# Column-halved hand-off of the second norm's output and the latent attention output from the vector engine to the PE transposes

A Trainium2 kernel in raw Bass, reviewed for correctness before it was run.

## The reference

~~~python
import numpy as np
import jax
import jax.numpy as jnp
def _softmax(x, axis=-1):
    return jax.nn.softmax(x, axis=axis)
def _gelu(x):
    return jax.nn.gelu(x, approximate=True)
def _silu(x):
    return jax.nn.silu(x)
def _sigmoid(x):
    return jax.nn.sigmoid(x)
def _layernorm(x, axis=-1, eps=1e-05):
    m = jnp.mean(x, axis=axis, keepdims=True)
    v = jnp.var(x, axis=axis, keepdims=True)
    return (x - m) / jnp.sqrt(v + eps)
def _scatter_add(tgt, idx, src, axis=0):
    return tgt.at[idx].add(src)
def _segment_sum(src, seg, n):
    return jax.ops.segment_sum(src, seg, n)
kernel_name = 'mk_perceiver_d1_seqx_r8_7be470'
def setup_inputs(seed: int=0):
    np.random.seed(seed)
    _w = jnp.asarray
    def _rec_inputs():
        import jax
        import jax.numpy as jnp
        _rk = jax.random.key(seed)
        x = -0.0005207 + 1.001 * jax.random.normal(jax.random.fold_in(_rk, 1), (32, 64, 256), jnp.float32)
        _lenS = 64 - jax.random.randint(jax.random.fold_in(_rk, 7), (32,), 0, max(1, 64 // 4) + 1, jnp.int32)
        _lenS2 = 1601 - jax.random.randint(jax.random.fold_in(_rk, 8), (32,), 0, max(1, 1601 // 4) + 1, jnp.int32)
        _ctx_2048P = jax.random.normal(jax.random.fold_in(_rk, 12), (32, 16, 256), jnp.float32)
        _ctx_2048c = jax.random.dirichlet(jax.random.fold_in(_rk, 512), 0.3 * jnp.ones((16,), jnp.float32), (32, 1601))
        _ctx_2048t = jnp.einsum('bsk,bkd->bsd', _ctx_2048c, _ctx_2048P)
        _ctx_2048t = _ctx_2048t * jax.lax.rsqrt(jnp.mean(jnp.square(_ctx_2048t)) + 1e-12) * 0.953939
        ctx_2048 = -5.72187e-05 + 0.999849 * (_ctx_2048t + 0.3 * jax.random.normal(jax.random.fold_in(_rk, 612), (32, 1601, 256), jnp.float32))
        _validS = jnp.arange(64)[None, :] < _lenS[:, None]
        _validS2 = jnp.arange(1601)[None, :] < _lenS2[:, None]
        _causal = jnp.tril(jnp.ones((64, 64), dtype=bool))
        mask_BxSx4224_bf0 = jnp.logical_not(jnp.ones((32, 64, 528), dtype=bool))
        return (x, ctx_2048, mask_BxSx4224_bf0)
    x, ctx_2048, mask_BxSx4224_bf0 = _rec_inputs()
    def _L0_xattn_setup():
        import jax, jax.numpy as jnp
        import numpy as np
        import math
        DIM = 256
        B, Q_LEN, KV_LEN = (8, 128, 512)
        key = jax.random.key(seed)
        ks = jax.random.split(key, 8)
        x = jax.random.normal(ks[0], (B, Q_LEN, DIM), dtype=jnp.float32)
        mask = jnp.zeros((B, Q_LEN, KV_LEN + Q_LEN), dtype=bool)
        k_cache = jax.random.normal(ks[1], (B, KV_LEN, DIM), dtype=jnp.float32)
        v_cache = jax.random.normal(ks[2], (B, KV_LEN, DIM), dtype=jnp.float32)
        scale = 1.0 / math.sqrt(DIM)
        wq = jax.random.normal(ks[3], (DIM, DIM), dtype=jnp.float32) * scale
        wk = jax.random.normal(ks[4], (DIM, DIM), dtype=jnp.float32) * scale
        wv = jax.random.normal(ks[5], (DIM, DIM), dtype=jnp.float32) * scale
        wo = jax.random.normal(ks[6], (DIM, DIM), dtype=jnp.float32) * scale
        return {'x': x, 'mask': mask, 'k_cache': k_cache, 'v_cache': v_cache, 'wq': wq, 'wk': wk, 'wv': wv, 'wo': wo}
    _L0_xattn_all = _L0_xattn_setup()
    _L0_xattn_in = {k: v for k, v in _L0_xattn_all.items() if k in ('wq', 'wk', 'wv', 'wo')}
    del _L0_xattn_all
    def _L0_attn_setup():
        import jax, jax.numpy as jnp
        import numpy as np
        D_MODEL = 256
        N_HEADS = 16
        HEAD_DIM = D_MODEL // N_HEADS
        D_LATENT = 64
        B = 2
        S = 256
        key = jax.random.key(seed)
        ks = jax.random.split(key, 7)
        sc = 0.02
        return {'x': jax.random.normal(ks[0], (B, S, D_MODEL), dtype=jnp.float32), 'W_q': jax.random.normal(ks[1], (D_MODEL, D_MODEL), dtype=jnp.float32) * sc, 'W_dkv': jax.random.normal(ks[2], (D_LATENT, D_MODEL), dtype=jnp.float32) * sc, 'W_uk': jax.random.normal(ks[3], (D_MODEL, D_LATENT), dtype=jnp.float32) * sc, 'W_uv': jax.random.normal(ks[4], (D_MODEL, D_LATENT), dtype=jnp.float32) * sc, 'W_o_w': jax.random.normal(ks[5], (D_MODEL, D_MODEL), dtype=jnp.float32) * sc, 'W_o_b': jax.random.normal(ks[6], (D_MODEL,), dtype=jnp.float32) * sc}
    _L0_attn_all = _L0_attn_setup()
    _L0_attn_in = {k: v for k, v in _L0_attn_all.items() if k in ('W_q', 'W_dkv', 'W_uk', 'W_uv', 'W_o_w', 'W_o_b')}
    del _L0_attn_all
    def _L0_ffn_setup():
        import jax, jax.numpy as jnp
        import numpy as np
        EPS = 1e-05
        def _quant_weight(w):
            scale = jnp.mean(jnp.abs(w)) + EPS
            wq = jnp.clip(jnp.round(w / scale), -1.0, 1.0)
            return (wq, scale)
        def _quant_act(x):
            s = jnp.max(jnp.abs(x), axis=-1, keepdims=True) / 127.0 + EPS
            xq = jnp.clip(jnp.round(x / s), -128.0, 127.0)
            return (xq, s)
        def _qlinear(x, w):
            wq, ws = _quant_weight(w)
            xq, xs = _quant_act(x)
            y = jnp.einsum('bsi,oi->bso', xq, wq)
            return y * xs * ws
        key = jax.random.key(seed)
        k1, k2, k3, k4 = jax.random.split(key, 4)
        H, I = (256, 1024)
        x = jax.random.normal(k1, (4, 512, H), dtype=jnp.float32)
        w_gate = jax.random.normal(k2, (I, H), dtype=jnp.float32) * (1.0 / np.sqrt(H))
        w_up = jax.random.normal(k3, (I, H), dtype=jnp.float32) * (1.0 / np.sqrt(H))
        w_down = jax.random.normal(k4, (H, I), dtype=jnp.float32) * (1.0 / np.sqrt(I))
        return {'x': x, 'w_gate': w_gate, 'w_up': w_up, 'w_down': w_down}
    _L0_ffn_all = _L0_ffn_setup()
    _L0_ffn_in = {k: v for k, v in _L0_ffn_all.items() if k in ('w_gate', 'w_up', 'w_down')}
    del _L0_ffn_all
    return {'x': x, 'ctx_2048': ctx_2048, 'mask_BxSx4224_bf0': mask_BxSx4224_bf0, 'L0_xattn_wq': _L0_xattn_in['wq'], 'L0_xattn_wk': _L0_xattn_in['wk'], 'L0_xattn_wv': _L0_xattn_in['wv'], 'L0_xattn_wo': _L0_xattn_in['wo'], 'L0_attn_W_q': _L0_attn_in['W_q'], 'L0_attn_W_dkv': _L0_attn_in['W_dkv'], 'L0_attn_W_uk': _L0_attn_in['W_uk'], 'L0_attn_W_uv': _L0_attn_in['W_uv'], 'L0_attn_W_o_w': _L0_attn_in['W_o_w'], 'L0_attn_W_o_b': _L0_attn_in['W_o_b'], 'L0_ffn_w_gate': _L0_ffn_in['w_gate'], 'L0_ffn_w_up': _L0_ffn_in['w_up'], 'L0_ffn_w_down': _L0_ffn_in['w_down']}
def reference(x, ctx_2048, mask_BxSx4224_bf0, L0_xattn_wq, L0_xattn_wk, L0_xattn_wv, L0_xattn_wo, L0_attn_W_q, L0_attn_W_dkv, L0_attn_W_uk, L0_attn_W_uv, L0_attn_W_o_w, L0_attn_W_o_b, L0_ffn_w_gate, L0_ffn_w_up, L0_ffn_w_down):
    import jax
    import jax.numpy as jnp
    def _L0_xattn_ref(x, mask, k_cache, v_cache, wq, wk, wv, wo):
        import jax, jax.numpy as jnp
        import numpy as np
        import math
        DIM = 256
        B, Q_LEN, KV_LEN = (8, 128, 512)
        q = jnp.einsum('bsd,ed->bse', x, wq)
        k_new = jnp.einsum('bsd,ed->bse', x, wk)
        v_new = jnp.einsum('bsd,ed->bse', x, wv)
        k = jnp.concatenate([k_cache, k_new], axis=1)
        v = jnp.concatenate([v_cache, v_new], axis=1)
        scale = 1.0 / math.sqrt(q.shape[-1])
        scores = jnp.einsum('bqd,bkd->bqk', q, k) * scale
        attn = jax.nn.softmax(scores, axis=-1)
        out = jnp.einsum('bqk,bkd->bqd', attn, v)
        return jnp.einsum('bqd,ed->bqe', out, wo)
    def _L0_attn_ref(x, W_q, W_dkv, W_uk, W_uv, W_o_w, W_o_b):
        import jax, jax.numpy as jnp
        import numpy as np
        D_MODEL = 256
        N_HEADS = 16
        HEAD_DIM = D_MODEL // N_HEADS
        D_LATENT = 64
        B = 2
        S = 256
        b, s, d = x.shape
        q = (x @ W_q.T).reshape(b, s, N_HEADS, HEAD_DIM).transpose(0, 2, 1, 3)
        c_kv = x @ W_dkv.T
        k = (c_kv @ W_uk.T).reshape(b, s, N_HEADS, HEAD_DIM).transpose(0, 2, 1, 3)
        v = (c_kv @ W_uv.T).reshape(b, s, N_HEADS, HEAD_DIM).transpose(0, 2, 1, 3)
        scores = jnp.einsum('bhqd,bhkd->bhqk', q, k)
        causal = jnp.arange(s)[:, None] < jnp.arange(s)[None, :]
        scores = jnp.where(causal, -jnp.inf, scores)
        attn = jax.nn.softmax(scores / np.sqrt(HEAD_DIM).astype(np.float32), axis=-1)
        ctx = jnp.einsum('bhqk,bhkd->bhqd', attn, v).transpose(0, 2, 1, 3).reshape(b, s, d)
        return ctx @ W_o_w.T + W_o_b
    def _L0_ffn_ref(x, w_gate, w_up, w_down):
        import jax, jax.numpy as jnp
        import numpy as np
        EPS = 1e-05
        def _quant_weight(w):
            scale = jnp.mean(jnp.abs(w)) + EPS
            wq = jnp.clip(jnp.round(w / scale), -1.0, 1.0)
            return (wq, scale)
        def _quant_act(x):
            s = jnp.max(jnp.abs(x), axis=-1, keepdims=True) / 127.0 + EPS
            xq = jnp.clip(jnp.round(x / s), -128.0, 127.0)
            return (xq, s)
        def _qlinear(x, w):
            wq, ws = _quant_weight(w)
            xq, xs = _quant_act(x)
            y = jnp.einsum('bsi,oi->bso', xq, wq)
            return y * xs * ws
        gate = jax.nn.silu(_qlinear(x, w_gate))
        up = _qlinear(x, w_up)
        return _qlinear(gate * up, w_down)
    x = x + _L0_xattn_ref(_layernorm(x, axis=-1), mask_BxSx4224_bf0, ctx_2048, ctx_2048, L0_xattn_wq, L0_xattn_wk, L0_xattn_wv, L0_xattn_wo)
    x = x + _L0_attn_ref(_layernorm(x, axis=-1), L0_attn_W_q, L0_attn_W_dkv, L0_attn_W_uk, L0_attn_W_uv, L0_attn_W_o_w, L0_attn_W_o_b)
    x = x + _L0_ffn_ref(_layernorm(x, axis=-1), L0_ffn_w_gate, L0_ffn_w_up, L0_ffn_w_down)
    return x
_drawn_inputs = setup_inputs
def setup_inputs(seed=0):
    import zlib
    import numpy as np
    out = dict(_drawn_inputs(seed))
    spreads = {}
    factors = {'L0_xattn_wk': 5.408,
     'L0_xattn_wv': 4.899,
     'L0_attn_W_q': 8.0,
     'L0_attn_W_dkv': 6.866,
     'L0_attn_W_uk': 8.0,
     'L0_attn_W_uv': 6.724,
     'L0_attn_W_o_w': 6.783,
     'L0_attn_W_o_b': 16.267}
    for name, (base, spread) in spreads.items():
        noise = np.random.default_rng([zlib.crc32(name.encode()), seed]).standard_normal(out[name].shape)
        drawn = base * np.exp(spread * noise) if base else spread * noise
        out[name] = jnp.asarray(drawn.astype(out[name].dtype))
    for name, factor in factors.items():
        out[name] = (out[name] * factor).astype(out[name].dtype)
    return out
~~~

## The kernel before

This version passed the check below.

Parts that the change does not touch are left out, as marked.

~~~python
from contextlib import ExitStack
import concourse.bass as bass
from concourse import mybir
ALU = mybir.AluOpType
ACT = mybir.ActivationFunctionType
AX = mybir.AxisListType
F32 = mybir.dt.float32
BF16 = mybir.dt.bfloat16
P = 128
HALF = 64
D = 256
DC = D // P
HEADS = 16
HD = D // HEADS
LATENT = 64
INNER = 1024
IC = INNER // P
BANK = 512
KV = 1601
FULL = KV // P
TAIL = KV - FULL * P
KEYS = KV + HALF
SPLIT = 1024
NEW = FULL + 1
EPS = 1e-5
QMAX = 127.0
MAGIC = 1.5 * 2.0 ** 23
HIDDEN = -1e30
NH = HEADS // DC
HP = HEADS // 2
HPW = 2 * (HD + 1)
def perceiver_kernel(nc, x, ctx_t, ctx_rows, ctx_tail, consts, wq, wk, wv, wo,
# ... lines 33 to 36 left out
    with ExitStack() as ctx:
        def sb(name, shape, dt=F32):
            return ctx.enter_context(nc.sbuf_tensor(name, shape, dt))
        def sem(name):
            return ctx.enter_context(nc.semaphore(name))
# ... lines 42 to 49 left out
        w_down_q = sb("w_down_q", [P, IC, D], BF16)
        consts_sb = sb("consts_sb", [P, P + HALF + NH + 2])
        ident = consts_sb[:, 0:P]
        hidden_one = consts_sb[:, P:P + HALF]
        head_rows = consts_sb[:, P + HALF:P + HALF + NH]
        own_rows = consts_sb[:, P + HALF + NH:]
        ident16 = sb("ident16", [P, P], BF16)
        hidden16 = sb("hidden16", [P, BANK // HALF, HALF], BF16)
# ... lines 58 to 68 left out
        x_res = sb("x_res", [P, D])
        xn1, xn2, xn3 = (sb(f"xn{n}", [P, D]) for n in (1, 2, 3))
        xn1_t, qk_t = sb("xn1_t", [P, DC, P]), sb("qk_t", [P, 2 * DC, P])
        q_t, k_t = qk_t[:, 0:DC, :], qk_t[:, DC:, :]
# ... lines 73 to 76 left out
        o1, o1_t = sb("o1", [P, D]), sb("o1_t", [P, DC, P])
        x1, x1b = sb("x1", [P, D]), sb("x1b", [P, D])
        xn2_t, q2_t = sb("xn2_t", [P, DC, P]), sb("q2_t", [P, DC, P])
        ckv_t = sb("ckv_t", [LATENT, P])
        k2_t = sb("k2_t", [P, P])
        k_heads = sb("k_heads", [P, DC, 2, NH, HALF])
        v_heads = sb("v_heads", [P, 2, HP, 2, HD + 1])
        smax = sb("smax", [P, HEADS])
        prob2 = sb("prob2", [P, HEADS, HALF])
        prob2_t = sb("prob2_t", [P, HP, P])
        sum2 = sb("sum2", [P, HEADS])
        o2, o2_t = sb("o2", [P, D]), sb("o2_t", [P, DC, P])
        x2 = sb("x2", [P, D])
        xq_round, xq = sb("xq_round", [P, D]), sb("xq", [P, D], BF16)
# ... lines 91 to 95 left out
        stats = [sb(f"stats{n}", [P, 6]) for n in range(3)]
        mean_var = [sb(f"mean_var{n}", [P, 2]) for n in range(3)]
        var_eps = [sb(f"var_eps{n}", [P, 1]) for n in range(3)]
        rstd = [sb(f"rstd{n}", [P, 1]) for n in range(3)]
        max_part, minus_max = sb("max_part", [P, 2]), sb("minus_max", [P, 1])
        sum_part, sum1, rsum1 = sb("sum_part", [P, 2]), sb("sum1", [P, 1]), sb("rsum1", [P, 1])
        xmax, xs, rxs = sb("xmax", [P, 1]), sb("xs", [P, 1]), sb("rxs", [P, 1])
        cg, ch, ch127 = sb("cg", [P, 1]), sb("ch", [P, 1]), sb("ch127", [P, 1])
        hmax, hs, rhs_, qh, sd = (sb(n, [P, 1]) for n in ("hmax", "hs", "rhs_", "qh", "sd"))
        S = ctx.enter_context(nc.psum_tensor("S", [P, 4 * BANK], F32))
        T = [ctx.enter_context(nc.psum_tensor(f"T{n}", [P, BANK], F32)) for n in range(2)]
        O = ctx.enter_context(nc.psum_tensor("O", [P, BANK], F32))
        M = ctx.enter_context(nc.psum_tensor("M", [P, BANK], F32))
        s = {n: sem(n) for n in (
            "consts_in", "cross_in", "weights_in", "gate_up_in", "down_in", "x_ln_in", "x_res_in", "wv_in", "y_out",
            "ctx_t_in0", "ctx_t_in1", "ctx_t_in2", "ctx_t_in3", "rows_in0", "rows_in1", "rows_in2", "rows_in3",
            "consts_made", "zeros_made", "wabs_made", "wsum_mm", "wscale_sum", "wscale_made", "wrecip_made",
            "wrounded", "wclipped", "wquant_made", "gscale_made",
            "xn1_t_mm", "qk_mm", "scores_lo_mm", "scores_mm", "v_mm", "prob_t_mm", "o1_mm",
            "o1_t_mm", "x1_mm", "xn2_t_mm", "q2_mm", "ckv_mm", "k2_lo_mm", "k2_hi_mm", "v2_mm", "scores2_mm",
            "prob2_t_mm", "o2_mm", "o2_t_mm", "x2_mm", "xq_t_mm", "gate_up_mm", "hq_t_mm", "down_mm",
            "stats_made0", "stats_made1", "stats_made2", "mean_made0", "mean_made1", "mean_made2",
            "var_made0", "var_made1", "var_made2", "rstd_made0", "rstd_made1", "rstd_made2",
            "xn1_made", "xn1_t_made", "qk_made", "v_made", "max_lo_made", "max_parts_made",
            "max_made", "exp_lo_done", "exp_done", "prob_new_made", "prob_t_half_made", "prob_t_made0", "prob_t_made1", "prob_t_made2", "prob_t_made3",
            "sum1_made", "rsum1_made", "o1_made", "o1_t_chunk_made", "o1_t_made", "x1_made", "x1b_made",
            "xn2_made", "xn2_t_chunk_made", "xn2_t_made", "q2_made", "ckv_made", "k2_t_made", "k_heads_lo", "k_heads_hi",
            "v_heads_made", "smax_made", "shifted", "exp2_done", "prob2_t_made0", "prob2_t_made1", "sum2_made", "o2_made",
            "o2_t_made", "x2_made",
            "xn3_made", "xmax_made", "xs_made", "rxs_made", "xq_rounded", "xq_made", "xq_t_made", "cg_made", "ch_made",
            "ch127_made", "tanh_made", "gated", "hidden_made", "hmax_made", "hs_made", "rhs_made",
            "qh_made", "sd_made", "h_rounded", "hq_made", "hq_t_made", "y_made",
            "h_half_rounded0", "h_half_rounded1", "hq_half_made", "hq_half_t_made0", "hq_half_t_made1")}
        def after(eng, name, value):
            if not (isinstance(value, int) and value <= 0):
                eng.wait_ge(s[name], value)
        def x2_of(j):
            return x1b if isinstance(j, int) and j == pairs - 1 else x2
        def alone(eng):
            eng.wait_ge(s["zeros_made"], 3)
        def run(eng, step):
            step(0, True, False, False, True)
            step(1, True, True, False, True)
            with eng.Fori(2, pairs - 1) as i:
                step(i, True, True, True, True)
            step(pairs - 1, True, True, True, False)
            step(pairs, False, True, True, False)
            step(pairs + 1, False, False, True, False)
        block = ctx.enter_context(nc.Block())
        @block.sync
        def _(sp):
# ... lines 147 to 163 left out
            sp.dma_start(consts_sb[:], consts).then_inc(s["consts_in"], 16)
            for dst, src in [(wq_sb, wq), (wk_sb, wk)]:
                sp.dma_start(dst[:], src).then_inc(s["cross_in"], 16)
            load_ctx_part(0, 0)
            sp.dma_start(wv_sb[:], wv).then_inc(s["wv_in"], 16)
# ... lines 169 to 172 left out
            sp.dma_start(x_res[:], x_pair[0]).then_inc(s["x_res_in"], 16)
            for dst, src in [(wo_sb, wo), (w_q_sb, w_q), (w_dkv_sb, w_dkv),
                             (w_uk_sb, w_uk), (w_uv_sb, w_uv), (w_o_sb, w_o),
                             (bias_sb, w_o_b.partition_broadcast(P))]:
                sp.dma_start(dst[:], src).then_inc(s["weights_in"], 16)
            after(sp, "scores_mm", 1)
            for n in (0, 1):
                load_ctx_part(1, n)
            for n, src in enumerate((w_gate, w_up)):
                sp.dma_start(w_raw[:, n, :], src).then_inc(s["gate_up_in"], 16)
            for n in (3, 2):
                load_ctx_part(1, n)
# ... lines 185 to 188 left out
                sp.dma_start(out_pair[j], y_sb[:]).then_inc(s["y_out"], 16)
            def step(i, current, before, oldest, coming):
                if coming and oldest:
                    load_x_ln(i + 1)
                if coming and before:
                    after(sp, "scores_mm", i + 1)
                    for n in (0, 1, 3, 2):
                        load_ctx_part(i + 1, n)
                if coming:
                    after(sp, "o1_mm", i + 1)
                    load_rows(i + 1)
                    after(sp, "x1_made", i + 1)
                    sp.dma_start(x_res[:], x_pair[i + 1]).then_inc(s["x_res_in"], 16)
                if oldest:
                    store(i - 2)
            run(sp, step)
            sp.wait_ge(s["y_out"], 16 * pairs)
        @block.tensor
        def _(pe):
            def half(b):
                return slice(HALF * b, HALF * b + HALF)
            def turn(dst, src, name):
                for c in range(DC):
                    mm = pe.transpose(dst[:, c * P:(c + 1) * P], src[:, c * P:(c + 1) * P], ident)
                mm.then_inc(s[name], 1)
            def project_t(dst, w, src_t, name):
                for e in range(DC):
                    for d in range(DC):
                        mm = pe.matmul(dst[:, e * P:(e + 1) * P], w[:, d, e * P:(e + 1) * P],
                                       src_t[:, d, :], start=(d == 0), stop=(d == DC - 1))
                if name is not None:
                    mm.then_inc(s[name], 1)
            def project(dst, src_t, w, name, second=None):
                for d in range(DC):
                    if d == 1 and second is not None:
                        after(pe, *second)
                    mm = pe.matmul(dst, src_t[:, d, :], w[:, d, :], start=(d == 0), stop=(d == DC - 1))
                mm.then_inc(s[name], 1)
            def cross_front_turn(i):
                after(pe, "xn1_made", i + 1)
                turn(T[1], xn1, "xn1_t_mm")
            def cross_queries(i):
                after(pe, "xn1_t_made", i + 1)
                project_t(M[:, 0:D], wq_sb, xn1_t, None)
            def cross_keys(i):
                project_t(M[:, D:2 * D], wk_sb, xn1_t, "qk_mm")
# ... lines 235 to 258 left out
            def turn_prob(i, g):
# ... lines 260 to 267 left out
                for c in range(4 * g, min(4 * g + 4, NEW + 1)):
                    dst = T[g % 2][:, (c % 4) * P:(c % 4 + 1) * P]
                    if c == NEW:
                        mm = pe.transpose(dst, prob_new[:], ident)
                    elif c == FULL:
                        mm = pe.transpose(dst[0:TAIL, :], prob[:, c * P:KV], ident)
                    else:
                        mm = pe.transpose(dst, prob[:, c * P:(c + 1) * P], ident)
                mm.then_inc(s["prob_t_mm"], 1)
            def cross_values(i, g):
# ... lines 278 to 281 left out
                for c in range(4 * g, min(4 * g + 4, FULL + 1)):
                    if c == 2:
                        after(pe, "prob_t_made0", i + 1)
                    for b in range(2):
                        if c < FULL:
                            pe.matmul(O[half(b), 0:D], prob_t[:, c, half(b)], rows_sb[b][:, c, :],
                                      start=(c == 0), stop=False, skip_group_check=True)
                        else:
                            pe.matmul(O[half(b), 0:D], prob_t[0:TAIL, c, half(b)], tail_sb[b][:],
                                      start=False, stop=False, skip_group_check=True)
                if g == 3:
                    pe.matmul(O[:, 0:D], prob_t[:, NEW, :], v_sb[:], start=False, stop=True,
                              skip_group_check=True).then_inc(s["o1_mm"], 1)
            def cross_out_turn(i):
                after(pe, "o1_made", i + 1)
                after(pe, "prob_t_made2", i + 1)
                turn(T[0], o1, "o1_t_mm")
            def cross_out(i):
                after(pe, "o1_t_chunk_made", i + 1)
                project(O[:, 0:D], o1_t, wo_sb, "x1_mm", ("o1_t_made", i + 1))
            def latent_turn(i):
                after(pe, "xn2_made", i + 1)
                turn(T[0], xn2, "xn2_t_mm")
            def latent_latents(i):
                for d in range(DC):
                    after(pe, "xn2_t_made" if d else "xn2_t_chunk_made", i + 1)
                    mm = pe.matmul(T[1][0:LATENT, 0:P], w_dkv_sb[:, d, :], xn2_t[:, d, :],
                                   start=(d == 0), stop=(d == DC - 1))
                mm.then_inc(s["ckv_mm"], 1)
            def latent_queries(i):
                project_t(T[0][:, 0:D], w_q_sb, xn2_t, "q2_mm")
            def latent_keys(i, coming):
                after(pe, "ckv_made", i + 1)
                after(pe, "v_made", i + 1 + int(coming))
                for bank, e, name in ((O, 0, "k2_lo_mm"), (T[1], 1, "k2_hi_mm")):
                    pe.matmul(bank[:, 0:P], w_uk_sb[:, e * P:(e + 1) * P], ckv_t[:],
                              start=True, stop=True).then_inc(s[name], 1)
            def latent_new_values(i, coming):
                after(pe, "qk_made", i + 1 + int(coming))
                pe.matmul(M[:, 0:D], ckv_t[:], w_uv_sb[:], start=True, stop=True).then_inc(s["v2_mm"], 1)
            def latent_scores(i, e):
                after(pe, "k_heads_hi" if e else "k_heads_lo", i + 1)
                after(pe, "q2_made", i + 1)
                pe.matmul(T[e][:], ident16[:], hidden16[:], start=True, stop=False, skip_group_check=True)
                for b in range(2):
                    mm = pe.matmul(T[e][half(b), :], q2_t[:, e, half(b)], k_heads[:, e, b, :, :],
                                   start=False, stop=True, skip_group_check=True)
                mm.then_inc(s["scores2_mm"], 1)
            def latent_prob_turn(j, g):
                after(pe, "v_heads_made", j + 1)
                after(pe, "exp2_done", 2 * j + g + 1)
                after(pe, "shifted", 2 * j + g + 1)
                for h in range(4 * g, 4 * g + 4):
                    mm = pe.transpose(T[g][:, (h % 4) * P:(h % 4 + 1) * P],
                                      prob2[:, 2 * h:2 * h + 2, :], ident)
                mm.then_inc(s["prob2_t_mm"], 1)
            def latent_values(j):
                for h in range(HP):
                    if h % 4 == 0:
                        after(pe, f"prob2_t_made{h // 4}", j + 1)
                    for b in range(2):
                        mm = pe.matmul(O[half(b), h * HPW:(h + 1) * HPW], prob2_t[:, h, half(b)],
                                       v_heads[:, b, h, :, :], start=True, stop=True)
                mm.then_inc(s["o2_mm"], 1)
            def latent_out_turn(j, last=False):
                after(pe, "o2_made", j + 1)
                if not last:
                    after(pe, "y_made", j)
                turn(M, o2, "o2_t_mm")
            def latent_out(j):
                after(pe, "o2_t_made", j + 1)
                project(M[:, 0:D], o2_t, w_o_sb, "x2_mm")
            def mlp_turn(j):
                after(pe, "xq_made", j + 1)
                t16 = M[:, 0:P].bitcast(BF16)
                for c in range(DC):
                    mm = pe.transpose(t16[:, c * P:(c + 1) * P], xq[:, c * P:(c + 1) * P], ident16[:])
                mm.then_inc(s["xq_t_mm"], 1)
            def gate_up(j, n, k):
                after(pe, "xq_t_made", j + 1)
                for d in range(DC):
                    mm = pe.matmul(S[:, (2 * n + k) * BANK:(2 * n + k + 1) * BANK], xq_t[:, d, :],
                                   (w_gate_q, w_up_q)[k][:, d, n * BANK:(n + 1) * BANK],
                                   start=(d == 0), stop=(d == DC - 1))
                mm.then_inc(s["gate_up_mm"], 1)
            def sum_weights(lo, hi):
                pe.matmul(M[:, lo:hi], ones[:], wabs[:, lo:hi], start=True, stop=True)\
                    .then_inc(s["wsum_mm"], 1)
            def hidden_turn(k, bank=O):
                after(pe, "hq_made", k + 1)
# ... lines 372 to 375 left out
            def hidden_turn_last(k):
                for n, bank in enumerate((O, T[0])):
                    after(pe, "hq_half_made", n + 1)
                    t16 = bank[:].bitcast(BF16)
# ... lines 380 to 413 left out
            def step(i, current, before, oldest, coming):
                j, k = i - 1, i - 2
                if not current:
                    if before:
                        step_last_latent(j, k)
# ... lines 419 to 431 left out
                if current:
                    cross_scores(i, 2)
                if not (before or oldest):
                    pe.wait_ge(s["wv_in"], 16)
                    cross_new_values(0)
                if before and not oldest:
                    pe.wait_ge(s["wabs_made"], 2)
                    after(pe, "v_heads_made", 1)
                    sum_weights(0, 2)
                if before:
# ... lines 442 to 453 left out
                if before:
                    if not oldest:
                        pe.wait_ge(s["wscale_sum"], 1)
                    latent_out_turn(j)
# ... lines 458 to 470 left out
                if before:
                    if not oldest:
                        pe.wait_ge(s["wquant_made"], 1)
                    gate_up(j, 0, 0)
                    if not oldest:
                        pe.wait_ge(s["wabs_made"], 3)
                        sum_weights(2, 3)
                        pe.wait_ge(s["wquant_made"], 2)
                    gate_up(j, 0, 1)
                if not (before or oldest):
                    pe.wait_ge(s["weights_in"], 16 * 7)
                if current:
# ... lines 483 to 487 left out
                if current:
                    cross_out(i)
                if before and not oldest:
                    pe.wait_ge(s["wscale_sum"], 2)
                if coming:
# ... lines 493 to 512 left out
        def _(dve):
            def norm_stats(n, i, src):
                dve.bn_stats(stats[n][:], src[:]).then_inc(s[f"stats_made{n}"], 1)
                alone(dve)
                after(dve, f"stats_made{n}", i + 1)
                dve.bn_aggr(mean_var[n][:], stats[n][:]).then_inc(s[f"mean_made{n}"], 1)
                after(dve, f"mean_made{n}", i + 1)
                dve.tensor_scalar(var_eps[n][:], mean_var[n][:, 1:2], EPS, None, ALU.add)\
                    .then_inc(s[f"var_made{n}"], 1)
            def norm(n, i, src, dst, name):
                after(dve, f"rstd_made{n}", i + 1)
                dve.tensor_scalar(dst[:], src[:], mean_var[n][:, 0:1], rstd[n][:],
                                  ALU.subtract, ALU.mult).then_inc(s[name], 1)
            def cross_norm(i):
                after(dve, "x_ln_in", 16 * (i + 1))
                norm_stats(0, i, x_ln)
                after(dve, "xn1_t_mm", i)
                norm(0, i, x_ln, xn1, "xn1_made")
            def cross_max_lo(i):
                after(dve, "scores_lo_mm", i + 1)
                dve.tensor_reduce(max_part[:, 0:1], S[:, 0:SPLIT], AX.X, ALU.max).then_inc(s["max_lo_made"], 1)
            def cross_max(i):
# ... lines 535 to 538 left out
                dve.tensor_scalar(minus_max[:], max_part[:, 0:1], max_part[:, 1:2], -1.0 / D ** 0.5,
                                  ALU.max, ALU.mult).then_inc(s["max_made"], 1)
            def copy_prob_t(i):
                after(dve, "prob_t_mm", 4 * i + 2)
                after(dve, "o1_mm", i)
                dve.tensor_copy(prob_t[:, 4:8, :], T[1][:]).then_inc(s["prob_t_made1"], 1)
            def cross_recip(i):
                after(dve, "exp_done", i + 1)
                dve.tensor_tensor(sum1[:], sum_part[:, 0:1], sum_part[:, 1:2], ALU.add)\
                    .then_inc(s["sum1_made"], 1)
                after(dve, "sum1_made", i + 1)
                dve.reciprocal(rsum1[:], sum1[:]).then_inc(s["rsum1_made"], 1)
            def cross_scale(i):
                after(dve, "rsum1_made", i + 1)
                after(dve, "o1_mm", i + 1)
                dve.tensor_scalar(o1[:], O[:, 0:D], rsum1[:], None, ALU.mult).then_inc(s["o1_made"], 1)
            def cross_add(i):
                after(dve, "x_res_in", 16 * (i + 1))
                after(dve, "x1b_made", i)
                after(dve, "x1_mm", i + 1)
                dve.tensor_tensor(x1[:], O[:, 0:D], x_res[:], ALU.add).then_inc(s["x1_made"], 1)
            def latent_stats(i):
                after(dve, "x1_made", i + 1)
                norm_stats(1, i, x1)
            def latent_norm(i):
                norm(1, i, x1, xn2, "xn2_made")
            def copy_ckv(i):
                after(dve, "ckv_mm", i + 1)
                dve.tensor_copy(ckv_t[:], T[1][0:LATENT, 0:P]).then_inc(s["ckv_made"], 1)
            def spread_keys(i):
                after(dve, "scores2_mm", 2 * i)
                after(dve, "k2_lo_mm", i + 1)
                src = O[:, 0:P].rearrange("p (b k) -> p b k", b=2)
                for b in range(2):
                    ins = dve.tensor_tensor(k_heads[:, 0, b],
                                            src[:, b, :].unsqueeze(1).to_broadcast([P, NH, HALF]),
                                            head_rows.unsqueeze(2).to_broadcast([P, NH, HALF]), ALU.mult)
                ins.then_inc(s["k_heads_lo"], 1)
            def latent_max(i, e):
                after(dve, "scores2_mm", 2 * i + e + 1)
                dve.tensor_reduce(smax[:, NH * e:NH * e + NH], T[e][:].rearrange("p (h k) -> p h k", k=HALF),
                                  AX.X, ALU.max).then_inc(s["smax_made"], 1)
            def latent_shift(i, e):
                after(dve, "smax_made", 2 * i + e + 1)
                after(dve, "prob2_t_mm", 2 * i)
                heads = slice(NH * e, NH * e + NH)
                dve.tensor_tensor(prob2[:, heads, :], T[e][:].rearrange("p (h k) -> p h k", k=HALF),
                                  smax[:, heads].unsqueeze(2).to_broadcast([P, NH, HALF]),
                                  ALU.subtract).then_inc(s["shifted"], 1)
            def latent_scale(j):
                after(dve, "o2_mm", j + 1)
                heads = O[:, 0:HP * HPW].rearrange("p (h c) -> p h c", c=HD + 1)
                dve.reciprocal(sum2[:], heads[:, :, HD]).then_inc(s["sum2_made"], 1)
                after(dve, "sum2_made", j + 1)
                dve.tensor_tensor(o2[:].rearrange("p (h c) -> p h c", c=HD), heads[:, :, 0:HD],
                                  sum2[:].unsqueeze(2).to_broadcast([P, HEADS, HD]), ALU.mult)\
                    .then_inc(s["o2_made"], 1)
            def latent_add(j):
                after(dve, "x1b_made", j + 1)
                after(dve, "x2_mm", j + 1)
                dve.tensor_tensor(x2_of(j)[:], M[:, 0:D], x1b[:], ALU.add).then_inc(s["x2_made"], 1)
                after(dve, "x2_made", j + 1)
                norm_stats(2, j, x2_of(j))
            def mlp_quantise(j):
                norm(2, j, x2_of(j), xn3, "xn3_made")
                after(dve, "xn3_made", j + 1)
                dve.tensor_reduce(xmax[:], xn3[:], AX.X, ALU.max, apply_absolute_value=True)\
                    .then_inc(s["xmax_made"], 1)
                after(dve, "xmax_made", j + 1)
                dve.tensor_scalar(xs[:], xmax[:], 1.0 / QMAX, EPS, ALU.mult, ALU.add).then_inc(s["xs_made"], 1)
                after(dve, "xs_made", j + 1)
                dve.reciprocal(rxs[:], xs[:]).then_inc(s["rxs_made"], 1)
                after(dve, "rxs_made", j + 1)
                dve.tensor_scalar(xq_round[:], xn3[:], rxs[:], MAGIC, ALU.mult, ALU.add)\
                    .then_inc(s["xq_rounded"], 1)
                after(dve, "xq_rounded", j + 1)
                dve.tensor_scalar(xq[:], xq_round[:], MAGIC, QMAX, ALU.subtract, ALU.min)\
                    .then_inc(s["xq_made"], 1)
                dve.tensor_scalar(cg[:], xs[:], gscale_half[:], None, ALU.mult).then_inc(s["cg_made"], 1)
                after(dve, "cg_made", j + 1)
                dve.tensor_scalar(ch[:], xs[:], cg[:], wscale[:, 1:2], ALU.mult, ALU.mult)\
                    .then_inc(s["ch_made"], 1)
                after(dve, "ch_made", j + 1)
                dve.tensor_scalar(ch127[:], ch[:], 1.0 / QMAX, None, ALU.mult).then_inc(s["ch127_made"], 1)
            def mlp_gate(j, n):
                after(dve, "gate_up_mm", 4 * j + 2 * n + 2)
                mlp_gated(j, n)
                mlp_times_up(j, n)
            def mlp_gated(j, n):
                after(dve, "tanh_made", 2 * j + n + 1)
                after(dve, "hq_made", j)
                dve.scalar_tensor_tensor(out=hidden[:, n, :], in0=gate_tanh[:, n, :], scalar=1.0,
                                         in1=S[:, 2 * n * BANK:(2 * n + 1) * BANK], op0=ALU.add, op1=ALU.mult)\
                    .then_inc(s["gated"], 1)
            def mlp_times_up(j, n):
                after(dve, "gated", 2 * j + n + 1)
                dve.tensor_tensor(hidden[:, n, :], hidden[:, n, :],
                                  S[:, (2 * n + 1) * BANK:(2 * n + 2) * BANK], ALU.mult).then_inc(s["hidden_made"], 1)
            def mlp_scales(j):
                after(dve, "hidden_made", 2 * (j + 1))
                dve.tensor_reduce(hmax[:], hidden[:], AX.XY, ALU.max, apply_absolute_value=True)\
                    .then_inc(s["hmax_made"], 1)
                after(dve, "hmax_made", j + 1)
                dve.tensor_scalar(hs[:], hmax[:], ch127[:], EPS, ALU.mult, ALU.add).then_inc(s["hs_made"], 1)
                after(dve, "hs_made", j + 1)
                dve.reciprocal(rhs_[:], hs[:]).then_inc(s["rhs_made"], 1)
                after(dve, "rhs_made", j + 1)
                dve.tensor_scalar(qh[:], rhs_[:], ch[:], None, ALU.mult).then_inc(s["qh_made"], 1)
                dve.tensor_scalar(sd[:], hs[:], wscale[:, 2:3], None, ALU.mult).then_inc(s["sd_made"], 1)
            def mlp_hidden(j):
                after(dve, "h_rounded", j + 1)
                after(dve, "hq_t_mm", j)
                dve.tensor_scalar(hq[:].rearrange("p (n c) -> p n c", n=2), hidden[:], MAGIC, QMAX,
                                  ALU.subtract, ALU.min).then_inc(s["hq_made"], 1)
            def mlp_add(j, bank=M):
                after(dve, "y_out", 16 * j)
                after(dve, "down_mm", j + 1)
                dve.scalar_tensor_tensor(out=y_sb[:], in0=bank[:, 0:D], scalar=sd[:], in1=x2_of(j)[:],
                                         op0=ALU.mult, op1=ALU.add).then_inc(s["y_made"], 1)
            def scale_weights(part):
                w = slice(0, 2) if part == 0 else slice(2, 3)
                dve.wait_ge(s["wsum_mm"], part + 1)
                dve.tensor_scalar(wscale[:, w], M[:, w], 1.0 / (D * INNER), EPS, ALU.mult, ALU.add)\
                    .then_inc(s["wscale_sum"], 1)
                dve.wait_ge(s["wscale_sum"], part + 1)
                dve.reciprocal(wrecip[:, w], wscale[:, w]).then_inc(s["wrecip_made"], 1)
                if part == 0:
                    dve.tensor_scalar(gscale_half[:], wscale[:, 0:1], 0.5, None, ALU.mult)\
                        .then_inc(s["gscale_made"], 1)
                    dve.wait_ge(s["gscale_made"], 1)
            def quantise_weights(n):
                dst = (w_gate_q, w_up_q, w_down_q)[n]
                w, q = w_raw[:, n, :], dst[:].rearrange("p a b -> p (a b)")
                dve.wait_ge(s["wrounded"], n + 1)
                dve.tensor_scalar(q, w, MAGIC, 1.0, ALU.subtract, ALU.min).then_inc(s["wclipped"], 1)
                dve.wait_ge(s["wclipped"], n + 1)
                dve.tensor_scalar(q, q, -1.0, None, ALU.max).then_inc(s["wquant_made"], 1)
            def copy_prob2_t(j):
                after(dve, "prob2_t_mm", 2 * j + 2)
                after(dve, "o2_mm", j)
                dve.tensor_copy(prob2_t[:, 4:8, :], T[1][:]).then_inc(s["prob2_t_made1"], 1)
            def step_last_latent(j, k):
                for e in range(2):
# ... lines 682 to 697 left out
            def step_last_mlp(k):
# ... lines 699 to 702 left out
                for n in range(2):
                    after(dve, f"h_half_rounded{n}", 1)
                    dve.tensor_scalar(hq[:, n * BANK:(n + 1) * BANK], hidden[:, n, :], MAGIC, QMAX,
                                      ALU.subtract, ALU.min).then_inc(s["hq_half_made"], 1)
                after(dve, "hq_t_mm", k + 2)
                dve.tensor_copy(hq_t[:, IC // 2:, :], T[0][:, 0:BANK // 2].bitcast(BF16))\
# ... lines 709 to 776 left out
        def _(act):
            def copy_q_k(i):
                after(act, "qk_mm", i + 1)
                after(act, "scores_mm", i)
                act.copy(qk_t[:], M[:]).then_inc(s["qk_made"], 1)
            def copy_turned(i, mm, src, dst, done, used=None):
                after(act, mm, i + 1)
                if used is not None:
                    after(act, used, i)
                act.copy(dst[:], src).then_inc(s[done], 1)
            def copy_by_chunks(i, mm, src, dst, done):
                after(act, mm, i + 1)
                act.copy(dst[:, 0, :], src[:, 0:P]).then_inc(s[done.replace("_made", "_chunk_made")], 1)
                act.copy(dst[:, 1, :], src[:, P:2 * P]).then_inc(s[done], 1)
            def copy_prob2_t(j):
                after(act, "prob2_t_mm", 2 * j + 1)
                after(act, "o2_mm", j)
                act.copy(prob2_t[:, 0:4, :], T[0][:]).then_inc(s["prob2_t_made0"], 1)
            def cross_exp_lo(i):
                after(act, "max_made", i + 1)
# ... lines 797 to 808 left out
            def copy_prob_t(i, g):
# ... lines 810 to 821 left out
                ins.then_inc(s[f"prob_t_made{g}"], 1)
            def tanh(j, n, count=None):
                after(act, "gate_up_mm", 4 * j + (2 * n + 1 if count is None else count))
                after(act, "cg_made", j + 1)
# ... lines 826 to 828 left out
            def copy_q2(i):
                after(act, "q2_mm", i + 1)
                after(act, "scores2_mm", 2 * i)
                act.copy(q2_t[:], T[0][:, 0:D]).then_inc(s["q2_made"], 1)
            def copy_k2(i):
                after(act, "k2_hi_mm", i + 1)
                after(act, "k_heads_hi", i)
                act.copy(k2_t[:], T[1][:, 0:P]).then_inc(s["k2_t_made"], 1)
            def copy_v2(i):
                after(act, "v2_mm", i + 1)
                after(act, "o2_mm", i)
                for b in range(2):
                    v = M[HALF * b:HALF * b + HALF, 0:D].rearrange("p (h t c) -> p h t c", t=2, c=HD)
                    for t in range(2):
                        ins = act.copy(v_heads[HALF * t:HALF * t + HALF, b, :, t, 0:HD], v[:, :, t, :])
                ins.then_inc(s["v_heads_made"], 1)
            def round_hidden(j):
                after(act, "qh_made", j + 1)
                act.activation(hidden[:], hidden[:], ACT.Copy, scale=qh[:], bias=MAGIC)\
                    .then_inc(s["h_rounded"], 1)
            def latent_exp(i, e):
                after(act, "shifted", 2 * i + e + 1)
                p = prob2[:, NH * e:NH * e + NH, :]
                act.activation(p, p, ACT.Exp, scale=1.0 / HD ** 0.5).then_inc(s["exp2_done"], 1)
            def copy_hq_t(j, bank=O):
                after(act, "hq_t_mm", j + 1)
# ... lines 855 to 937 left out
        def _(pool):
# ... lines 939 to 942 left out
            def spread_prob_new(i):
                after(pool, "exp_done", i + 1)
                after(pool, "prob_t_mm", 4 * i)
                pool.tensor_tensor(prob_new[:].rearrange("p (b k) -> p b k", b=2),
                                   prob[:, KV:KEYS].unsqueeze(1).to_broadcast([P, 2, HALF]),
                                   own_rows.unsqueeze(2).to_broadcast([P, 2, HALF]),
                                   ALU.mult).then_inc(s["prob_new_made"], 1)
            def add_bias(i):
                after(pool, "x1_made", i + 1)
                after(pool, "x2_made", i)
                pool.tensor_tensor(x1b[:], x1[:], bias_sb[:], ALU.add).then_inc(s["x1b_made"], 1)
            def spread_keys(i):
                after(pool, "k2_t_made", i + 1)
                after(pool, "scores2_mm", 2 * i)
                for b in range(2):
                    ins = pool.tensor_tensor(
                        k_heads[:, 1, b],
                        k2_t[:, HALF * b:HALF * b + HALF].unsqueeze(1).to_broadcast([P, NH, HALF]),
                        head_rows.unsqueeze(2).to_broadcast([P, NH, HALF]), ALU.mult)
                ins.then_inc(s["k_heads_hi"], 1)
            def round_weights(weights):
                for n in weights:
# ... lines 965 to 999 left out
def kernel(x, ctx_2048, mask_BxSx4224_bf0, L0_xattn_wq, L0_xattn_wk, L0_xattn_wv, L0_xattn_wo,
# ... lines 1001 to 1032 left out
    ins = [nc.dram_tensor(k, v.shape, mybir.dt.from_np(v.dtype), kind="ExternalInput").ap()
           for k, v in arrays.items()]
    out = nc.dram_tensor("out", (batch * seq, width), F32, kind="ExternalOutput").ap()
# ... lines 1036 to 1039 left out
~~~

## The change

The second layernorm result `xn2` and the normalised latent attention output `o2` are each produced in two 128-column halves, and each half has its own semaphore. The PE can then transpose the first half while the vector engine still writes the second. `turn` takes an optional second wait, placed before its second transpose. The arithmetic and the layouts stay as they were; only the latency between the vector engine and the PE is meant to shrink.

~~~diff
--- before.py
+++ after.py
@@ -118,10 +118,10 @@
             "var_made0", "var_made1", "var_made2", "rstd_made0", "rstd_made1", "rstd_made2",
             "xn1_made", "xn1_t_made", "qk_made", "v_made", "max_lo_made", "max_parts_made",
             "max_made", "exp_lo_done", "exp_done", "prob_new_made", "prob_t_half_made", "prob_t_made0", "prob_t_made1", "prob_t_made2", "prob_t_made3",
             "sum1_made", "rsum1_made", "o1_made", "o1_t_chunk_made", "o1_t_made", "x1_made", "x1b_made",
-            "xn2_made", "xn2_t_chunk_made", "xn2_t_made", "q2_made", "ckv_made", "k2_t_made", "k_heads_lo", "k_heads_hi",
-            "v_heads_made", "smax_made", "shifted", "exp2_done", "prob2_t_made0", "prob2_t_made1", "sum2_made", "o2_made",
+            "xn2_chunk_made", "xn2_made", "xn2_t_chunk_made", "xn2_t_made", "q2_made", "ckv_made", "k2_t_made", "k_heads_lo", "k_heads_hi",
+            "v_heads_made", "smax_made", "shifted", "exp2_done", "prob2_t_made0", "prob2_t_made1", "sum2_made", "o2_chunk_made", "o2_made",
             "o2_t_made", "x2_made",
             "xn3_made", "xmax_made", "xs_made", "rxs_made", "xq_rounded", "xq_made", "xq_t_made", "cg_made", "ch_made",
             "ch127_made", "tanh_made", "gated", "hidden_made", "hmax_made", "hs_made", "rhs_made",
             "qh_made", "sd_made", "h_rounded", "hq_made", "hq_t_made", "y_made",
@@ -206,10 +206,12 @@
         @block.tensor
         def _(pe):
             def half(b):
                 return slice(HALF * b, HALF * b + HALF)
-            def turn(dst, src, name):
+            def turn(dst, src, name, second=None):
                 for c in range(DC):
+                    if c == 1 and second is not None:
+                        after(pe, *second)
                     mm = pe.transpose(dst[:, c * P:(c + 1) * P], src[:, c * P:(c + 1) * P], ident)
                 mm.then_inc(s[name], 1)
             def project_t(dst, w, src_t, name):
                 for e in range(DC):
@@ -299,10 +301,10 @@
             def cross_out(i):
                 after(pe, "o1_t_chunk_made", i + 1)
                 project(O[:, 0:D], o1_t, wo_sb, "x1_mm", ("o1_t_made", i + 1))
             def latent_turn(i):
-                after(pe, "xn2_made", i + 1)
-                turn(T[0], xn2, "xn2_t_mm")
+                after(pe, "xn2_chunk_made", i + 1)
+                turn(T[0], xn2, "xn2_t_mm", ("xn2_made", i + 1))
             def latent_latents(i):
                 for d in range(DC):
                     after(pe, "xn2_t_made" if d else "xn2_t_chunk_made", i + 1)
                     mm = pe.matmul(T[1][0:LATENT, 0:P], w_dkv_sb[:, d, :], xn2_t[:, d, :],
@@ -343,12 +345,12 @@
                         mm = pe.matmul(O[half(b), h * HPW:(h + 1) * HPW], prob2_t[:, h, half(b)],
                                        v_heads[:, b, h, :, :], start=True, stop=True)
                 mm.then_inc(s["o2_mm"], 1)
             def latent_out_turn(j, last=False):
-                after(pe, "o2_made", j + 1)
+                after(pe, "o2_chunk_made", j + 1)
                 if not last:
                     after(pe, "y_made", j)
-                turn(M, o2, "o2_t_mm")
+                turn(M, o2, "o2_t_mm", ("o2_made", j + 1))
             def latent_out(j):
                 after(pe, "o2_t_made", j + 1)
                 project(M[:, 0:D], o2_t, w_o_sb, "x2_mm")
             def mlp_turn(j):
@@ -560,9 +562,13 @@
             def latent_stats(i):
                 after(dve, "x1_made", i + 1)
                 norm_stats(1, i, x1)
             def latent_norm(i):
-                norm(1, i, x1, xn2, "xn2_made")
+                after(dve, "rstd_made1", i + 1)
+                for c, name in enumerate(("xn2_chunk_made", "xn2_made")):
+                    cols = slice(c * P, c * P + P)
+                    dve.tensor_scalar(xn2[:, cols], x1[:, cols], mean_var[1][:, 0:1], rstd[1][:],
+                                      ALU.subtract, ALU.mult).then_inc(s[name], 1)
             def copy_ckv(i):
                 after(dve, "ckv_mm", i + 1)
                 dve.tensor_copy(ckv_t[:], T[1][0:LATENT, 0:P]).then_inc(s["ckv_made"], 1)
             def spread_keys(i):
@@ -589,11 +595,13 @@
                 after(dve, "o2_mm", j + 1)
                 heads = O[:, 0:HP * HPW].rearrange("p (h c) -> p h c", c=HD + 1)
                 dve.reciprocal(sum2[:], heads[:, :, HD]).then_inc(s["sum2_made"], 1)
                 after(dve, "sum2_made", j + 1)
-                dve.tensor_tensor(o2[:].rearrange("p (h c) -> p h c", c=HD), heads[:, :, 0:HD],
-                                  sum2[:].unsqueeze(2).to_broadcast([P, HEADS, HD]), ALU.mult)\
-                    .then_inc(s["o2_made"], 1)
+                for c, name in enumerate(("o2_chunk_made", "o2_made")):
+                    h = slice(c * NH, c * NH + NH)
+                    dve.tensor_tensor(o2[:, c * P:c * P + P].rearrange("p (h c) -> p h c", c=HD),
+                                      heads[:, h, 0:HD], sum2[:, h].unsqueeze(2).to_broadcast([P, NH, HD]),
+                                      ALU.mult).then_inc(s[name], 1)
             def latent_add(j):
                 after(dve, "x1b_made", j + 1)
                 after(dve, "x2_mm", j + 1)
                 dve.tensor_tensor(x2_of(j)[:], M[:, 0:D], x1b[:], ALU.add).then_inc(s["x2_made"], 1)
~~~

## The check

The check is the build for the chip, then a run in the instruction-level simulator with its race detector on. The run must end, and the outputs must be finite and agree with the reference within bounds. The ways it can end:

A. it passes
B. a data race: two accesses to the same memory (SBUF, PSUM or DRAM) that nothing orders, a PSUM bank conflict among them
C. a semaphore race: a wait that different increments can meet, or an increment or clear that is not ordered with a wait and can change what the wait sees
D. deadlock or hang: instructions wait on each other for ever, whether the build finds the cycle, the simulator stops, or the run times out
E. NaN or inf turns up in an output or on the way
F. wrong values: finite, but they differ from the reference by more than the check allows
G. a read of memory that was never written or still holds another tile's data, or an access out of bounds
H. the build refuses the kernel: no space, an operand or instruction that the hardware rules do not allow, or a check of the builder such as low-precision accumulation
I. the chip stops the program with an error

## The review, before the run

The change adds one new overlap in two places: the PE transposes columns 0 to 127 while the DVE writes columns 128 to 255.

**`xn2` data.** `latent_norm` writes `xn2[:, cols]` for columns 0:128 and then 128:256, incrementing `xn2_chunk_made` and then `xn2_made`. `latent_turn` waits for `xn2_chunk_made` at `i + 1`. `turn` then issues `after(pe, *second)`, here `xn2_made` at `i + 1`, before the `c == 1` transpose. Each transpose reads `src[:, c * P:(c + 1) * P]`, exactly the half its wait covers, so the overlapping read and write touch disjoint bytes.

**`o2` data.** The scheme is the same with `o2_chunk_made` and `o2_made`. The wait on `sum2_made` precedes both multiplies, so neither reads a stale reciprocal.

**PSUM banks.** During the overlap the second `o2` multiply reads `O` while the PE writes only `M`. The second `xn2` operation touches no PSUM while the PE writes `T[0]`. The next PE write to `O` comes after the whole of `latent_out_turn`, which has by then waited for `o2_made`.

**Earlier readers of `M` and `T[0]`.** The early start could lose an ordering that the old wait supplied. The first-half instruction sits where the old single instruction sat on the DVE and has the same predecessors.
- For `M`, the chain `o2_mm`, `v_heads_made`, `copy_v2` still precedes the first transpose, and `after(pe, "y_made", j)` is still issued before it. With `last=True` that wait is absent, as before, and the DVE predecessors are unchanged.
- For `T[0]`, `cross_out` still waits for `o1_t_made` first.

**Reuse on the next trip.** The PE passes both halves' semaphores before it issues `o2_t_mm` or `xn2_t_mm`. The next writes of `o2` and `sum2` wait for a later `o2_mm`. The next writes of `x1`, `mean_var[1]` and `xn2` follow a later `x1_mm`. Both signals are later in PE order, so no half is overwritten while it is being read.

**Consumers of the transposes.** `turn` increments its semaphore only on the last transpose, so that count still means both halves are in PSUM. The ACT copies keyed on it need no change.

**Counts.** Each new semaphore rises by 1 per pair and is awaited at pair index + 1, in the peeled steps and in `Fori` alike. Each has one producer instruction and one consumer. The dictionary grows from 131 names to 133, against the 256 hardware semaphores on the core in the Trainium skill's overview, of which some are reserved.

**Deadlock.** The DVE goes from the first half to the second with no wait between them. The PE's mid-turn wait therefore cannot close a cycle.

**Shapes.** `NH` = 16 / 2 = 8.
- `o2[:, c * P:c * P + P]` splits into 8 × 16.
- `heads` is 16 × 17 = 272 columns of `O`, and `heads[:, h, 0:HD]` is [128, 8, 16].
- `sum2[:, h]` broadcasts to [128, 8, 16], so the head ranges 0:8 and 8:16 match the column halves.
- Every operand starts at partition 0 and is fp32. The multiply still has only one tensor input in PSUM.

**Numerics.** Each element gets the same operations with the same scalars, so the values are unchanged. Both halves are fully written before they are read, so no unwritten bytes are reached.

**Least trust.** The DVE's `step_last_latent` body is not shown, while the PE's `latent_out_turn` has a `last` form. If the last latent step computed `o2` with its own code and incremented only `o2_made`, the PE would wait for ever on `o2_chunk_made`. `latent_scale` is the only visible producer of `o2`. That makes a separate producer unlikely.

Chances: A 94%, B 2%, C 0.5%, D 1.5%, E 0.3%, F 0.6%, G 0.3%, H 0.6%, I 0.2%.

Forecast: A

## The result

The version passed the check.

## Which parts matter

Each of these was run through the same check:

- the change without its part at lines 564 to 564 (from `norm(1, i, x1, xn2, "xn2_made")`) of the kernel before: deadlocked ("DeadlockException: Deadlock detected! / simulate(): machine quiescent with 49 timeline(s) still parked — deadlock: /   core 0 I-109: parked on SemWait { wait: SyncWait { sync_type: semaphore, id: 131, ant_name: Some("scores_mm"), wait_mode: sem_ge_imm, wait_value: Some(2), wait_reg: None }, receive_overhead_ns: 0 }")
- the change without its part at lines 593 to 595 (from `dve.tensor_tensor(o2[:].rearrange("p (h c) -> p h c", c=HD), heads[:, `) of the kernel before: deadlocked ("DeadlockException: Deadlock detected! / simulate(): machine quiescent with 15 timeline(s) still parked — deadlock: /   core 0 I-118: parked on SemWait { wait: SyncWait { sync_type: semaphore, id: 134, ant_name: Some("o1_mm"), wait_mode: sem_ge_imm, wait_value: Some(2), wait_reg: None }, receive_overhead_ns: 0 }")

## Why

The version passed the check, and each of its two hand-offs holds because every wait covers exactly the columns that are read next.

**`xn2`.** On the DVE, `latent_norm` writes columns 0 to 127 with `xn2_chunk_made`, then columns 128 to 255 with `xn2_made`. On the PE, `latent_turn` waits for `xn2_chunk_made` at `i + 1`. `turn` runs `after(pe, *second)` at `c == 1`, ahead of the transpose that reads `src[:, c * P:(c + 1) * P]`. The overlapped write and read are on different columns.

**`o2`.** The pattern is the same. Heads 0 to 7 are 8 × 16 = 128 columns, so `h = slice(c * NH, c * NH + NH)` matches `o2[:, c * P:c * P + P]`. During the overlap the DVE reads `O` and the PE writes `M`, so no bank is shared.

**The banks the PE now writes earlier.** Before `M` is written, `latent_prob_turn` has waited for `v_heads_made` at `j + 1`, and so for the copy out of `M`. `after(pe, "y_made", j)` remains ahead of the first transpose, except with `last=True`, where it was absent before the change too. Before `T[0]` is written by `latent_turn`, `cross_out` has waited for `o1_t_made`.

**Reuse.** `turn` increments `xn2_t_mm` or `o2_t_mm` only on its last transpose, after both waits. The next write of either buffer depends on a later PE signal, `x1_mm` or `o2_mm`.

Two runs decide that the producer halves are needed. With either taken out, the PE still waits for a chunk semaphore that no visible line increments.

- **Without the `xn2` split:** the quoted waiter needs `scores_mm` at 2. In visible code that value is asked for by the sync engine in step 1, `after(sp, "scores_mm", i + 1)`, and by `copy_q_k` at pair 2. The likely holder is the PE in `latent_turn(0)`, waiting for `xn2_chunk_made` at 1 ahead of the second pair's scores. The call's place in the PE's step is not printed, so this is inferred from the message.
- **Without the `o2` split:** the waiter needs `o1_mm` at 2. In the sync engine's step 1 that wait, `after(sp, "o1_mm", i + 1)`, stands after the one on `scores_mm`. `cross_scale(1)` and `copy_prob_t(2)` ask for the same value. In the PE's step 1, `latent_out_turn(j)` with j = 0 stands after `cross_scores(i, 2)` and before `cross_out(i)`. The PE waits there for `o2_chunk_made` at 1. The place of `cross_values` in the step is not printed; that the second `o1_mm` comes after this wait is inferred from the message.

If both quoted waiters are the sync engine, the second run got further than the first. That fits a PE stopped at a later place, but the messages name no engine.

Small slips that would break it or undo its purpose, not run:
- Omitting the `second` argument of either `turn` call would let the second transpose read columns the DVE is still writing.
- Swapping the two names in the `enumerate` would release the PE's first wait only after the second half, and the overlap would be lost.
- Splitting `o2` at a column that is not a multiple of 16 would break the head view.

The evidence does not settle whether the second waits were ever needed for the timing the simulator drew. It also does not show whether the change saves time.

## On a chip

The pass says nothing of speed: the Trainium skill's VectorE page gives each SBUF- or PSUM-source DVE instruction a fixed cost, so the two halves pay it twice, and no timing is shown. The ordering should carry over, since in the code each half's increment is attached to the DVE instruction that writes it, and the skill's PSUM page says such updates fire on completion. No run on a chip is shown.

## The review in hindsight

The forecast was right. The deciding step was to match each wait to the columns read after it: "Each transpose reads `src[:, c * P:(c + 1) * P]`, exactly the half its wait covers". The second was to ask what the old, later wait had also been ordering, and to find the waits that still protect `M` and `T[0]`.

Its place of least trust was the unprinted `step_last_latent`: a separate producer of `o2` there that incremented only `o2_made` would leave the PE waiting for ever on `o2_chunk_made`. The two left-out runs show that a missing chunk increment does deadlock this kernel. The pass shows that every chunk wait the PE reached was met, the last pair's included, so the worry was of the right kind and did not apply.

The count of names, 131 to 133, agrees with the printed dictionary. No real flaw is found in the printed steps.

## What to carry to other kernels

When one result is handed over in parts, pair every new wait with an instruction that increments its semaphore on every trip, peeled last steps included; each producer split taken out alone ended here in a deadlock. The message of such a deadlock may name a waiter on quite another semaphore, as `scores_mm` and `o1_mm` did here, so trace back to the engine that should have raised it. When a consumer is allowed to start earlier, also check what the old wait protected besides the data: here the banks `M` and `T[0]`.
